# A change to a kernel

A Trainium2 kernel in Tile. Each change is traced through the code before it is run; then its result is given, and at the end why.

## The inputs

From the reference program:

~~~python
kernel_name = 'mk_conv_preact_d4_conv_nchw32_f53d75'
~~~

The reference program's inputs, by name, type and shape:

~~~text
x: float32 [8, 32, 256, 256]
L0_conv_w1: float32 [32, 32, 3, 3]
L0_conv_b1: float32 [32]
L0_conv_g1: float32 [32]
L0_conv_beta1: float32 [32]
L0_conv_w2: float32 [32, 32, 3, 3]
L0_conv_b2: float32 [32]
L0_conv_g2: float32 [32]
L0_conv_beta2: float32 [32]
L1_conv_t_grid: float32 [1, 256]
L1_conv_x_grid: float32 [1, 256]
L1_conv_wp1r: float32 [32, 32, 4]
L1_conv_wp1i: float32 [32, 32, 4]
L1_conv_wp2r: float32 [32, 32, 4]
L1_conv_wp2i: float32 [32, 32, 4]
L1_conv_wrr: float32 [32, 32, 4, 4]
L1_conv_wri: float32 [32, 32, 4, 4]
L2_conv_pn_g: float32 [32]
L2_conv_pn_b: float32 [32]
L2_conv_k1_ln_g: float32 [16]
L2_conv_k1_ln_b: float32 [16]
L2_conv_k1_ws: float32 [16, 128]
L2_conv_k1_wb: float32 [16, 16]
L2_conv_k1_bb: float32 [16]
L2_conv_k2_ln_g: float32 [16]
L2_conv_k2_ln_b: float32 [16]
L2_conv_k2_ws: float32 [16, 128]
L2_conv_k2_wb: float32 [16, 16]
L2_conv_k2_bb: float32 [16]
L2_conv_k3_ln_g: float32 [32]
L2_conv_k3_ln_b: float32 [32]
L2_conv_k3_ws: float32 [32, 256]
L2_conv_k3_wb: float32 [32, 32]
L2_conv_k3_bb: float32 [32]
L2_conv_k4_ln_g: float32 [32]
L2_conv_k4_ln_b: float32 [32]
L2_conv_k4_ws: float32 [32, 256]
L2_conv_k4_wb: float32 [32, 32]
L2_conv_k4_bb: float32 [32]
~~~

## The kernel

This version passes the check below. Parts that the changes do not touch are left out, as marked.

~~~python
import math
from contextlib import ExitStack, contextmanager
import numpy as np
import concourse.bass as bass
import concourse.tile as tile
from concourse import mybir
from concourse._compat import with_exitstack
F32 = mybir.dt.float32
F32R = mybir.dt.float32r
AF = mybir.ActivationFunctionType
ALU = mybir.AluOpType
AX = mybir.AxisListType
PSUM = bass.MemoryType.PSUM
DRAM = bass.MemoryType.DRAM
P = 128
NB = 8
NC = 32
H = W = 256
RB = 64
NPIX = RB * W
FD = 512
# ... lines 22 to 32 left out
class Ctx:
    def __init__(self, tc, ins, norms):
        self.tc = tc
        self.nc = tc.nc
        self.ins = ins
        self.norms = norms
    @contextmanager
    def layer(self, name):
        with self.tc.tile_pool(name=f"c{name}", bufs=1) as self.const, self.tc.tile_pool(name=f"s{name}", bufs=1) as self.stat:
            self.kept = {}
            yield
    def keep(self, name, pool=None):
        if name not in self.kept:
            src = self.ins[name]
            t = (pool or self.const).tile(list(src.shape), F32, name=f"k_{name}", tag=f"k_{name}", bufs=1)
            self.nc.sync.dma_start(t[:], src)
            if pool is not None:
                return t
            self.kept[name] = t
        return self.kept[name]
# ... lines 53 to 58 left out
def rsqrt_col(cx, out, var, eps, tag):
    nc = cx.nc
    n = out.shape[-1]
    ve = cx.stat.tile([P, n], F32, name="ve", tag=f"ve_{tag}", bufs=2)
    half = cx.stat.tile([P, n], F32, name="half", tag=f"half_{tag}", bufs=2)
    nc.vector.tensor_scalar(ve[:], var, eps, None, ALU.add)
    nc.gpsimd.memset(half[:], -0.5)
    nc.gpsimd.tensor_tensor(out, ve[:], half[:], ALU.pow)
def combine_stats(cx, psum, mv, avg, eps, scale, bias):
    nc = cx.nc
    s = lambda tag: cx.stat.tile([P, 1], F32, name=tag, tag=f"cs_{tag}", bufs=2)
# ... lines 70 to 78 left out
    nc.vector.scalar_tensor_tensor(bias, m[:], -1.0, scale, ALU.mult, ALU.mult)
def flat(ap):
    return ap.rearrange("p a b -> p (a b)")
def cut_factor(cx, work, psum, sq, n):
    nc = cx.nc
    ones = cx.keep("ones32")
    pq = psum.tile([P, 2, FD], F32, name="pq", tag="q")
    for t in range(n // FD):
        nc.tensor.matmul(pq[:, t, :], ones[:], sq[:, t * FD : (t + 1) * FD], start=True, stop=True)
    s = work.tile([P, 2 * FD], F32, name="cut", tag="cut")
    nc.vector.tensor_scalar(s[:, :n], flat(pq)[:, :n], 1.0 / RADIUS**2, 1.0, ALU.mult, ALU.max)
# ... lines 90 to 92 left out
def conv_and_cut(cx, work, psum, pad, wconv, bias, out_dram, bn):
    nc = cx.nc
    for g in range(16):
        acc = psum.tile([P, 2, FD], F32, name="acc", tag="acc")
        for tap in range(9):
            dy, dx = divmod(tap, 3)
            for t in range(2):
                r = 4 * g + 2 * t + dy
                nc.tensor.matmul(
                    acc[:, t, :],
# ... lines 103 to 107 left out
        sq = work.tile([P, 2 * FD], F32, name="sq", tag="sq", bufs=4)
        nc.scalar.activation(sq[:], flat(acc), AF.Square, bias=bias)
        s = cut_factor(cx, work, psum, sq, 2 * FD)
        v = work.tile([P, 2 * FD], F32, name="cv", tag="cv")
        nc.vector.scalar_tensor_tensor(v[:], flat(acc), bias, s[:], ALU.add, ALU.mult)
# ... lines 113 to 121 left out
def artanh_over(cx, work, psum, squares):
    nc = cx.nc
    gather = cx.keep("gather")
    q = psum.tile([P, 2, FD], F32, name="pn", tag="q")
    for t, sq in enumerate(squares):
        nc.tensor.matmul(
            q[:32, 0, :], gather[:, t, :], sq, start=t == 0, stop=t == len(squares) - 1
# ... lines 129 to 136 left out
    nc.scalar.activation(p[:], w[:], AF.Ln, bias=1.0)
    nc.scalar.activation(z[:], w[:], AF.Ln, bias=1.0, scale=-1.0)
# ... lines 139 to 150 left out
def first_pass(cx, x, v1):
    nc = cx.nc
    bn = cx.stat.tile([P, NB * 32, 6], F32, name="bn", tag="bn")
    vec = cx.keep("vec0")
    spread, halo, g8 = cx.keep("spread"), cx.keep("halo"), cx.keep("avg_gn")
    nc.scalar.preload_act_table_set(LOG_SET)
    with (
        cx.tc.tile_pool(name="padA", bufs=2) as padp,
        cx.tc.tile_pool(name="workA", bufs=2) as work,
        cx.tc.tile_pool(name="psA", bufs=2, space=PSUM) as psum,
    ):
        wconv = cx.keep("cw1", padp)
        for b in range(NB):
# ... lines 164 to 166 left out
            for lo, hi in zip(cuts, cuts[1:]):
                for rb in range(4):
                    a, z = max(lo, rb == 0), min(hi, RB + 2 - (rb == 3))
# ... lines 170 to 173 left out
            gs = cx.stat.tile([P, 32, 6], F32, name="gs", tag="gs", bufs=2)
            for t in range(32):
                nc.vector.bn_stats(gs[:, t, :], pad[:, 1 + 2 * t : 3 + 2 * t, 1 : W + 1])
            mv = cx.stat.tile([P, 2], F32, name="mv", tag="mv", bufs=2)
            nc.vector.bn_aggr(mv[:], gs[:])
            sb = cx.stat.tile([P, 2], F32, name="sb", tag="sb", bufs=2)
            combine_stats(cx, psum, mv, g8, GN_EPS, sb[:, 0:1], sb[:, 1:2])
            sc, nb = sb[:, 0:1], sb[:, 1:2]
            edge = pad[:, 0 : RB + 2 : RB + 1, 1 : W + 1]
            sq = work.tile([P, 2 * FD], F32, name="sq", tag="sq", bufs=4)
            nc.scalar.activation(
                sq[:, :FD].rearrange("p (a b) -> p a b", a=2), edge, AF.Square, bias=nb, scale=sc
            )
            f = artanh_over(cx, work, psum, [sq[:, :FD]])
# ... lines 188 to 190 left out
            for i, r in enumerate((0, RB + 1)):
# ... lines 192 to 195 left out
            for g in range(4):
                squares = []
                for i in range(4):
                    r = 1 + 16 * g + 4 * i
                    rows = pad[:, r : r + 4, 1 : W + 1]
                    sq = work.tile([P, 2 * FD], F32, name="sq", tag="sq", bufs=4)
                    nc.scalar.activation(
                        sq[:].rearrange("p (a b) -> p a b", a=4), rows, AF.Square, bias=nb, scale=sc
                    )
                    nc.vector.tensor_scalar(rows, rows, sc, nb, ALU.mult, ALU.add)
                    squares += [sq[:, :FD], sq[:, FD:]]
                f = artanh_over(cx, work, psum, squares)
                for i in range(4):
                    r = 1 + 16 * g + 4 * i
                    rows = pad[:, r : r + 4, 1 : W + 1]
# ... lines 211 to 215 left out
                    nc.vector.tensor_tensor(
                        rows, rows, flat(pf).rearrange("p (a b) -> p a b", a=4), ALU.mult
# ... lines 218 to 222 left out
def batch_norm(cx, bn, gamma, beta, tag):
    nc = cx.nc
    mv = cx.stat.tile([P, 2], F32, name="bmv", tag=f"bmv{tag}")
    nc.vector.bn_aggr(mv[:], bn[:])
    sb = cx.stat.tile([P, 2], F32, name="bsb", tag=f"bsb{tag}")
    with cx.tc.tile_pool(name=f"psBN{tag}", bufs=1, space=PSUM) as psum:
        combine_stats(cx, psum, mv, cx.keep("avg_bn"), BN_EPS, sb[:, 0:1], sb[:, 1:2])
    nc.vector.tensor_tensor(sb[:, 0:1], sb[:, 0:1], gamma, ALU.mult)
    nc.vector.scalar_tensor_tensor(sb[:, 1:2], sb[:, 1:2], gamma, beta, ALU.mult, ALU.add)
    return sb
def second_pass(cx, v1, sb, v2):
    nc = cx.nc
    bn = cx.stat.tile([P, NB * 32, 6], F32, name="bn", tag="bn")
    vec, halo = cx.keep("vec0"), cx.keep("halo")
    sc, tb = sb[:, 0:1], sb[:, 1:2]
    with (
        cx.tc.tile_pool(name="padB", bufs=2) as padp,
        cx.tc.tile_pool(name="workB", bufs=2) as work,
        cx.tc.tile_pool(name="psB", bufs=2, space=PSUM) as psum,
    ):
        wconv = cx.keep("cw2", padp)
        for b in range(NB):
            pad = padp.tile([P, RB + 2, W + 2], F32, name="pad", tag="pad")
            clear_border(cx, pad)
            rows = v1[b].rearrange("p (r w) -> p r w", w=W)
            nc.sync.dma_start(pad[32:128, 0, 1 : W + 1], rows[0:96, RB - 1, :])
            nc.sync.dma_start(pad[0:96, RB + 1, 1 : W + 1], rows[32:128, 0, :])
            for g in range(4):
                nc.sync.dma_start(
                    pad[:, 1 + 16 * g : 17 + 16 * g, 1 : W + 1], rows[:, 16 * g : 16 * g + 16, :]
                )
            def cut_relu(rows, n, k):
                as_rows = lambda t: t[:, :n].rearrange("p (a b) -> p a b", a=k)
                sq = work.tile([P, 2 * FD], F32, name="sq", tag="sq", bufs=4)
                nc.scalar.activation(as_rows(sq), rows, AF.Square, bias=tb, scale=sc)
                nc.scalar.activation(rows, rows, AF.Relu, bias=tb, scale=sc)
                return as_rows(cut_factor(cx, work, psum, sq, n))
            s = cut_relu(pad[:, 0 : RB + 2 : RB + 1, 1 : W + 1], FD, 2)
            for i, r in enumerate((0, RB + 1)):
# ... lines 262 to 265 left out
            for g in range(16):
                rows = pad[:, 1 + 4 * g : 5 + 4 * g, 1 : W + 1]
                s = cut_relu(rows, 2 * FD, 4)
                nc.vector.tensor_tensor(rows, rows, s, ALU.mult)
# ... lines 270 to 273 left out
def third_pass(cx, v2, sb, x, x1):
    nc = cx.nc
    norms = cx.norms.tile([P, NB, 2], F32, name="norm1", tag="norm1")
    gather, spread = cx.keep("gather"), cx.keep("spread")
    sc, tb = sb[:, 0:1], sb[:, 1:2]
    NT = 8
    CH = NT * FD
    with (
        cx.tc.tile_pool(name="workC", bufs=2) as work,
        cx.tc.tile_pool(name="psC", bufs=2, space=PSUM) as psum,
    ):
        def square_norms(src, bias, scale):
            q = psum.tile([32, FD], F32, name="q", tag="n")
            for i in range(NT // 2):
                sq = work.tile([P, 2 * FD], F32, name="sq", tag="sq", bufs=4)
                nc.scalar.activation(
                    sq[:], src[:, i * 2 * FD : (i + 1) * 2 * FD], AF.Square, bias=bias, scale=scale
                )
                for t in range(2):
                    k = 2 * i + t
                    nc.tensor.matmul(
                        q[:], gather[:, k, :], sq[:, t * FD : (t + 1) * FD], start=k == 0, stop=k == NT - 1
                    )
            return q
        def times(src, f):
            for i in range(NT // 2):
# ... lines 300 to 302 left out
                part = src[:, i * 2 * FD : (i + 1) * 2 * FD]
                nc.vector.tensor_tensor(part, part, flat(pf), ALU.mult)
        for b in range(NB):
            xin = x[b].rearrange("c (rb r) w -> rb c (r w)", rb=4)
            xout = x1[b].rearrange("c (rb r) w -> rb c (r w)", rb=4)
            gs = cx.stat.tile([P, 32, 6], F32, name="gs", tag="gs", bufs=2)
            for g in range(NPIX // CH):
                cols = slice(g * CH, (g + 1) * CH)
# ... lines 311 to 316 left out
                nc.scalar.activation(v[:], v[:], AF.Relu, bias=tb, scale=sc)
# ... lines 318 to 331 left out
                for t in range(NT):
                    nc.vector.bn_stats(gs[:, g * NT + t, :], xt[:, t * FD : (t + 1) * FD])
                nc.sync.dma_start(xout[:, :, cols], xt[:])
            mv = cx.stat.tile([P, 2], F32, name="mv", tag="mv", bufs=2)
            nc.vector.bn_aggr(mv[:], gs[:])
            combine_stats(
                cx, psum_view(psum), mv, cx.keep("avg_gn"), GN_EPS, norms[:, b, 0:1], norms[:, b, 1:2]
            )
    return norms
def psum_view(pool):
    class View:
        def tile(self, shape, dtype, name, tag):
            return pool.tile(shape, dtype, name=name, tag="f")
    return View()
def spread_norms(cx, norms):
    nc = cx.nc
    pick, quarter = cx.keep("pick"), cx.keep("quarter")
    out = cx.stat.tile([P, NB, 2, NC], F32, name="norm1s", tag="norm1s")
    with (
        cx.tc.tile_pool(name="spw", bufs=2) as work,
        cx.tc.tile_pool(name="spp", bufs=2, space=PSUM) as psum,
    ):
        for b in range(NB):
            d = work.tile([P, 2, NC], F32, name="d", tag="d")
            for i in range(2):
                nc.vector.tensor_scalar(d[:, i, :], pick[:], norms[:, b, i : i + 1], None, ALU.mult)
            p = psum.tile([P, 2 * NC], F32, name="p", tag="p")
            nc.tensor.matmul(p[:], quarter[:], flat(d), start=True, stop=True)
            nc.vector.tensor_copy(out[:, b].rearrange("p a c -> p (a c)"), p[:])
    return out
def laplace_forward(cx, x1, norms, scratch):
    nc = cx.nc
    KP = NC * M1
    with (
        cx.tc.tile_pool(name="g", bufs=1) as gp,
        cx.tc.tile_pool(name="wl", bufs=2) as work,
    ):
# ... lines 369 to 371 left out
        cosm, sinm, nsinm = (cx.keep(n, gp) for n in ("dft_cos", "dft_sin", "dft_nsin"))
        freq = cx.keep("dft_freq", gp)
        with cx.tc.tile_pool(name="pg", bufs=2, space=PSUM) as psum:
            for axis, grid in ((0, "L1_conv_x_grid"), (1, "L1_conv_t_grid")):
                zg = gp.tile([P, 3], F32, name="zg", tag=f"zg{axis}")
                nc.sync.dma_start(zg[:], cx.ins[grid][:, 0:3].to_broadcast([P, 3]))
# ... lines 378 to 381 left out
                BL = 2 * FD
                for blk in range(NC * KP // BL):
                    cols = slice(blk * BL, (blk + 1) * BL)
                    wr = work.tile([P, BL], F32, name="wr", tag="wr")
                    wi = work.tile([P, BL], F32, name="wi", tag="wi")
                    for t, part in ((wr, "r"), (wi, "i")):
                        src = cx.ins[f"L1_conv_wp{axis + 1}{part}"].rearrange("(o i) k p -> o (i k p)", o=1)
                        nc.sync.dma_start(t[:], src[:, cols].to_broadcast([P, BL]))
# ... lines 390 to 398 left out
                    for h in range(BL // FD):
                        hc = slice(h * FD, (h + 1) * FD)
# ... lines 401 to 405 left out
                        lo = blk * BL + h * FD
                        if axis == 0:
                            i0 = lo // KP
# ... lines 409 to 413 left out
                        else:
                            k = slice(lo // M2, (lo + FD) // M2)
# ... lines 416 to 418 left out
                            nc.scalar.copy(g2b[:, k, 1, :], re)
                            nc.scalar.mul(g2b[:, k, 0, :], im, -1.0)
        acc = gp.tile([NB * M1, 2, NC, 2, M2], F32, name="racc", tag="racc")
        nc.vector.memset(acc[:], 0.0)
        with (
            cx.tc.tile_pool(name="pz", bufs=1, space=PSUM) as psz,
            cx.tc.tile_pool(name="pt", bufs=2, space=PSUM) as pst,
        ):
            for i in range(NC):
# ... lines 428 to 430 left out
                nc.sync.dma_start(rr[:], cx.ins["res"][:, i])
                xn = work.tile([P, NB, SUB], F32, name="xn", tag="xn")
                nc.vector.tensor_tensor(
                    xn[:], xs[:, :, 0:W:2], norms[:, :, 0, i : i + 1].to_broadcast([P, NB, SUB]), ALU.mult
                )
                nc.vector.tensor_tensor(
                    xn[:], xn[:], norms[:, :, 1, i : i + 1].to_broadcast([P, NB, SUB]), ALU.add
# ... lines 438 to 448 left out
                half = NB // 2
                zt = zs.rearrange("p c k b m -> p b (c k) m")
                zf = pz.rearrange("p b (c m) -> p b c m", m=M1)
                nc.scalar.copy(zt[:, :half], zf[:, :half])
                nc.vector.tensor_copy(zt[:, half:], zf[:, half:])
                pt = pst.tile([NB * M1, NC * 2 * M2], F32, name="pt", tag="pt")
                for k in range(NC):
                    o = pt[:, k * 2 * M2 : (k + 1) * 2 * M2]
                    ik = i * NC + k
                    for c, g2 in enumerate((g2a, g2b)):
# ... lines 459 to 465 left out
                for c in range(2):
                    m = work.tile([NB * M1, NC * 2 * M2], F32, name="m", tag=f"m{c}")
                    a = acc[:, c].rearrange("p k c q -> p (k c q)")
                    nc.vector.tensor_tensor(m[:], pt[:], rr[:, c, :], ALU.mult)
                    nc.vector.tensor_tensor(a, a, m[:], ALU.add)
        res = gp.tile([NB * M1, 2, NC, M2], F32, name="res1", tag="res1")
        nc.vector.tensor_tensor(res[:, 0], acc[:, 0, :, 0, :], acc[:, 0, :, 1, :], ALU.subtract)
        nc.vector.tensor_tensor(res[:, 1], acc[:, 1, :, 0, :], acc[:, 1, :, 1, :], ALU.add)
        for c in range(2):
            nc.sync.dma_start(scratch[c], res[:, c].rearrange("p k q -> p (k q)"))
def laplace_inverse(cx, x1, scratch, x2):
    nc = cx.nc
    KP = NC * M1
    BL = 4
    with (
        cx.tc.tile_pool(name="c1", bufs=1) as cp,
        cx.tc.tile_pool(name="e", bufs=2) as ep,
        cx.tc.tile_pool(name="wi", bufs=2) as work,
        cx.tc.tile_pool(name="pu", bufs=3, space=PSUM) as psu,
        cx.tc.tile_pool(name="po", bufs=3, space=PSUM) as pso,
    ):
        poles = cx.keep("poles", cp)
        mask = cx.keep("mask_k", cp)
# ... lines 489 to 505 left out
        for axis, grid in ((0, "L1_conv_x_grid"), (1, "L1_conv_t_grid")):
            nc.sync.dma_start(zgrid[:, axis, :], cx.ins[grid].to_broadcast([P, W]))
        st = cp.tile([P, NB, NC, 6], F32, name="st2", tag="st2")
        for blk in range(NC // BL):
            for axis in range(2):
# ... lines 511 to 532 left out
                if axis == 0:
# ... lines 534 to 536 left out
                    nc.scalar.copy(e2[:, :, 1, :], e1[:, :, 0, :])
# ... lines 538 to 541 left out
            for j in range(BL):
# ... lines 543 to 545 left out
                for b in range(NB):
                    pu = psu.tile([P, 2, W], F32, name="pu", tag="pu")
                    for c, e in enumerate((ea, eb)):
                        nc.tensor.matmul(
                            flat(pu),
# ... lines 551 to 556 left out
                    nc.scalar.copy(us[:], pu[:])
# ... lines 558 to 563 left out
                    nc.vector.scalar_tensor_tensor(
                        xt[:, b, :], flat(po), 1.0 / (SUB * SUB), xt[:, b, :], ALU.mult, ALU.add
                    )
                    nc.vector.bn_stats(st[:, b, i, :], xt[:, b, :])
                nc.sync.dma_start(x2[:, i].rearrange("b (y t) w -> y b (t w)", t=2), xt[:])
        return row_norms(cx, cp, psu, st)
def row_norms(cx, pool, psum, st):
    nc = cx.nc
    avg, pick = cx.keep("avg_all", pool), cx.keep("pick")
# ... lines 573 to 576 left out
    s6 = st.rearrange("p b c s -> p (b c) s")
# ... lines 578 to 585 left out
    def average(src, out):
        p = psum.tile([P, 2, W], F32, name="pu", tag="pu")
        nc.tensor.matmul(p[:, 0, :n], avg[:], f2(src), start=True, stop=True)
        nc.vector.tensor_copy(f2(pm), p[:, 0, :n])
        pair = pm.rearrange("p b (g s) -> p (b g) s", s=2)
        o = out.rearrange("p b (g s) -> p (b g) s", s=2)
        for s in range(2):
            nc.vector.tensor_tensor(o[:, :, s], pair[:, :, 0], pair[:, :, 1], ALU.add)
        nc.vector.tensor_scalar(f2(out), f2(out), 0.5, None, ALU.mult)
    m, v = t("m"), t("v")
    average(mean, m)
    nc.vector.tensor_tensor(f2(dif), f2(mean), f2(m), ALU.subtract)
    nc.vector.tensor_tensor(f2(dif), f2(dif), f2(dif), ALU.mult)
    nc.vector.tensor_tensor(f2(var), f2(var), f2(dif), ALU.add)
    average(var, v)
    rs, nb = t("rs"), t("nb")
    rsqrt_col(cx, f2(rs), f2(v), GN_EPS, "r")
    nc.vector.scalar_tensor_tensor(f2(nb), f2(m), -1.0, f2(rs), ALU.mult, ALU.mult)
    out = cx.norms.tile([P, NB, 2], F32, name="norm2", tag="norm2")
    for k, src in enumerate((rs, nb)):
        nc.vector.tensor_tensor(pm[:], src[:], pick[:].unsqueeze(1).to_broadcast([P, NB, NC]), ALU.mult)
        nc.vector.tensor_reduce(out[:, :, k], pm[:], AX.X, ALU.add)
    return out
class Kan:
    def __init__(self, cx, k, pool, center, slot):
        nc = cx.nc
        self.w = cx.keep(f"kb{k}", pool)
        self.silu = cx.keep(f"ks{k}", pool)
        nc.vector.tensor_scalar(self.silu[:], self.silu[:], 0.5, None, ALU.mult)
        vec = cx.keep(f"kv{k}", pool)
        self.bias = vec[:, 1:2]
        t = lambda tag, n: pool.tile([P, n], F32, name=tag, tag=f"{tag}{k}")
        gam, rb, self.b2, self.nb2 = t("gam", 1), t("rb", 2), t("b2", 2), t("nb2", 2)
        nc.vector.tensor_scalar(gam[:], vec[:, 0:1], 1.75, None, ALU.mult)
        self.gam = gam[:]
        nc.vector.scalar_tensor_tensor(
            rb[:], vec[:, 2:3].to_broadcast([P, 2]), 1.75, cx.keep("grid", pool)[:], ALU.mult, ALU.subtract
        )
        nc.vector.tensor_scalar(self.b2[:], rb[:], 2.0, None, ALU.mult)
        nc.vector.scalar_tensor_tensor(self.nb2[:], rb[:], -1.0, rb[:], ALU.mult, ALU.mult)
# ... lines 626 to 635 stand in the diff
        cp, big, work = pool("cm", 1), pool("bm", 1), pool("wm", 2)
        pcmp, pacc, pq = (
            pool(name, bufs, space=PSUM) for name, bufs in (("pcmp", 1), ("pacc", 2), ("pq", 5))
        )
        bank = lambda: pq.tile([P, FD], F32, name="q", tag="q")
        center = {k: cx.keep(f"center_{k}", cp) for k in ("a", "b", "c")}
        kans = {
            k: Kan(cx, k, cp, center[lay], slot)
            for k, lay, slot in ((1, "b", 0), (2, "c", 1), (3, "a", 2), (4, "a", 3))
        }
        ident = cx.keep("ident", cp)
# ... lines 647 to 654 stand in the diff
        nc.vector.tensor_scalar(one_more[:, :, 1], norms[:, :, 1], kans[4].bias, None, ALU.add)
        nbc = cp.tile([P, NB], F32, name="nbc", tag="nbc")
        nc.vector.tensor_copy(nbc[:], norms[:, :, 1])
        pb = bank()
        nc.tensor.matmul(pb[:, :NB], center["a"][:], nbc[:], start=True, stop=True)
        by = cp.tile([P, NB], F32, name="by", tag="by")
        nc.vector.tensor_copy(by[:], pb[:, :NB])
        state = {}
        part = lambda t: slice(t * FD, (t + 1) * FD)
        tile_of = lambda tag, bufs, n=N: big.tile([P, n], F32, name=tag, tag=tag, bufs=bufs)
        def image(n):
            b, k = batches[n]
# ... lines 667 to 741 stand in the diff
            for i, half in enumerate(s[f"rs{m}"]):
                nc.tensor.matmul(rs[:], outof[g, m, :], half[g, :], start=i == 0, stop=i == 1)
            return rs
        def twice_silu(dst, src):
            th = work.tile([P, FD], F32, name="th", tag="th", bufs=2)
            nc.scalar.activation(th[:], src, AF.Tanh, scale=0.5)
            nc.vector.scalar_tensor_tensor(dst, th[:], 1.0, src, ALU.add, ALU.mult)
# ... lines 749 to 757 stand in the diff
                        p = 64 * h + 16 * g
                        nc.sync.dma_start(
                            rep[64 * h : 64 * h + 64, g, :],
                            tp[p : p + 16, :].unsqueeze(1).to_broadcast([16, 4, FD]),
                        )
                else:
                    nc.sync.dma_start(
                        rep[:, g, :], tp[32 * g : 32 * g + 32, :].unsqueeze(1).to_broadcast([32, 4, FD])
                    )
            return rep
        def fast_kan(m, rep, silu):
            kan = kans[m + 1]
# ... lines 770 to 776 stand in the diff
                    nc.tensor.matmul(
# ... lines 778 to 802 stand in the diff
            rs = deviations(s, 4, t)
            y = s["x"][:, part(t)]
            nc.vector.scalar_tensor_tensor(y, y, pn[:, 0:1], rs[:], ALU.mult, ALU.mult)
# ... lines 806 to 813 stand in the diff
                for f in range(2):
                    p = 32 * rb + 16 * f
# ... lines 816 to 830 stand in the diff
            def first(t):
                return prepare(s, 0, t, s["yb"][:, part(t)])
            def second(t, rep):
# ... lines 834 to 873 stand in the diff
        def map_3(n):
            s = state[n]
            def first(t):
                return prepare(s, 2, t, s["x"][:, part(t)])
            def second(t, rep):
                acc = fast_kan(2, rep, s["sy"][:, part(t)])
                z = work.tile([P, FD], F32, name="z", tag="z", bufs=8)
                nc.vector.scalar_tensor_tensor(z[:], acc[:], kans[3].bias, s["aa"][:, part(t)], ALU.add, ALU.add)
                s.setdefault("z", []).append(z)
            return first, second
        def map_4(n):
            s = state[n]
# ... lines 886 to 898 stand in the diff
                nc.sync.dma_start(xr[:], xin[:, :, at])
                nc.vector.tensor_scalar(
                    xr[:], xr[:], one_more[:, b, 0:1], one_more[:, b, 1:2], ALU.mult, ALU.add
                )
                acc = fast_kan(3, rep, s["z"][t][:])
                nc.vector.tensor_tensor(xr[:], acc[:], xr[:], ALU.add)
                if at.start == 0:
                    state["gs"] = cx.stat.tile([P, NPIX // FD, 6], F32, name="gs", tag="gs", bufs=2)
                gs = state["gs"]
                nc.vector.bn_stats(gs[:, at.start // FD, :], xr[:])
                nc.sync.dma_start(x3[b][:, at], xr[:])
                if at.stop == NPIX:
                    mv = cx.stat.tile([P, 2], F32, name="mv", tag="mv", bufs=2)
                    nc.vector.bn_aggr(mv[:], gs[:])
                    combine_stats(
                        cx, bank_view, mv, cx.keep("avg_gn"), GN_EPS, out_norms[:, b, 0:1], out_norms[:, b, 1:2]
                    )
            return first, second
# ... lines 917 to 953 stand in the diff
        drain(0)
    return out_norms
def binary_pattern(cx, x3, norms, out):
    nc = cx.nc
    R = 8
    n = R * W
    with cx.tc.tile_pool(name="wp", bufs=2) as work:
        for b in range(NB):
            rows = x3[b].rearrange("p (r w) -> p r w", w=W)
            dst = out[b].rearrange("c (rb r) w -> rb c (r w)", rb=4)
            for k in range(RB // R):
                raw = work.tile([P, R + 2, W], F32, name="raw", tag="raw")
                lo, hi = k * R - 1, k * R + R + 1
                if k == 0:
                    nc.gpsimd.memset(raw[0:32, 0, :], 0.0)
                    nc.sync.dma_start(raw[32:128, 0, :], rows[0:96, RB - 1, :])
                if hi > RB:
                    nc.gpsimd.memset(raw[96:128, R + 1, :], 0.0)
                    nc.sync.dma_start(raw[0:96, R + 1, :], rows[32:128, 0, :])
                a, z = max(lo, 0), min(hi, RB)
                nc.sync.dma_start(raw[:, a - lo : z - lo, :], rows[:, a:z, :])
                v = work.tile([P, R + 2, W + 2], F32, name="v", tag="v")
                nc.gpsimd.memset(v[:, :, 0:1], 0.0)
                nc.gpsimd.memset(v[:, :, W + 1 : W + 2], 0.0)
                nc.vector.tensor_scalar(
                    v[:, :, 1 : W + 1], raw[:], norms[:, b, 0:1], norms[:, b, 1:2], ALU.mult, ALU.add
                )
                if k == 0:
                    nc.gpsimd.memset(v[0:32, 0, 1 : W + 1], 0.0)
                if hi > RB:
                    nc.gpsimd.memset(v[96:128, R + 1, 1 : W + 1], 0.0)
                acc = work.tile([P, R, W], F32, name="acc", tag="acc")
                first = True
                for dy, dx, near, far in ((1, 1, 128, 1), (1, 0, 64, 2), (1, -1, 32, 4), (0, 1, 16, 8)):
                    s = work.tile([P, R + 1, W + 2], F32, name="s", tag="s", bufs=3)
                    r0 = 0 if dy else 1
                    c0, c1 = (0, W + 1) if dx == 1 else (1, W + 1) if dx == 0 else (1, W + 2)
                    d = s[:, r0 : R + 1, c0:c1]
# ... lines 992 to 995 left out
                    here = s[:, 1 : R + 1, 1 : W + 1]
                    there = s[:, 1 - dy : R + 1 - dy, 1 - dx : W + 1 - dx]
                    t = acc if first else work.tile([P, R, W], F32, name="t", tag="t")
                    nc.vector.scalar_tensor_tensor(
                        t[:], here, float(near) / far, there, ALU.mult, ALU.subtract
                    )
                    if not first:
                        nc.vector.scalar_tensor_tensor(acc[:], t[:], float(far), acc[:], ALU.mult, ALU.add)
                    first = False
                fa = acc.rearrange("p r w -> p (r w)")
                nc.vector.tensor_scalar(fa, fa, 15.0, 1.0 / 255.0, ALU.add, ALU.mult)
                nc.vector.tensor_tensor(acc[:], acc[:], raw[:, 1 : R + 1, :], ALU.add)
                nc.sync.dma_start(dst[:, :, k * n : (k + 1) * n], fa)
@with_exitstack
def layers(ctx: ExitStack, tc: tile.TileContext, ins, out):
    dram = ctx.enter_context(tc.tile_pool(name="dram", bufs=1, space=DRAM))
    cx = Ctx(tc, ins, ctx.enter_context(tc.tile_pool(name="norms", bufs=1)))
# ... lines 1013 to 1015 left out
    with cx.layer("0"):
        vec = cx.keep("vec0")
        v1, v2 = image("v1_", [P, NPIX]), image("v2_", [P, NPIX])
        bn = first_pass(cx, ins["x"], v1)
        sb = batch_norm(cx, bn, vec[:, 1:2], vec[:, 2:3], 1)
        bn = second_pass(cx, v1, sb, v2)
        sb = batch_norm(cx, bn, vec[:, 4:5], vec[:, 5:6], 2)
        norms = third_pass(cx, v2, sb, ins["x"], x1)
# ... lines 1024 to 1026 left out
    with cx.layer("1"):
        laplace_forward(cx, x1, spread_norms(cx, norms), scratch)
        norms = laplace_inverse(cx, x1, scratch, x2)
    tc.strict_bb_all_engine_barrier()
    x3 = image("x3_", [P, NPIX])
    with cx.layer("2"):
        norms = mixing(cx, x2, norms, x3)
    tc.strict_bb_all_engine_barrier()
    binary_pattern(cx, x3, norms, out)
def _constants():
# ... lines 1037 to 1040 left out
    out = {"ident": np.eye(P, dtype=f), "ones32": same(p // 32)}
# ... lines 1042 to 1044 left out
    into = np.zeros((P, 5, 32), f)
    for m, (lay, row) in enumerate((("b", 0), ("c", 8), ("a", 16), ("a", 20), ("a", 24))):
        into[p, m, row + blocks[lay]] = 1.0 / np.sum(blocks[lay] == 0)
    out["into"] = into
    out["outof"] = np.ascontiguousarray(np.tile((into > 0).astype(f).transpose(2, 1, 0), (4, 1, 1)))
# ... lines 1050 to 1071 left out
def _block_diagonal(blocks, where):
    out = np.zeros((P, blocks.shape[0], P), np.float32)
    for rows, cols in where:
        out[np.ix_(rows, range(blocks.shape[0]), cols)] = blocks.transpose(1, 0, 2)
    return out
def _laid_out(a):
# ... lines 1078 to 1101 left out
    for k, (feat, block) in feature.items():
        ws, wb = a[f"L2_conv_k{k}_ws"], a[f"L2_conv_k{k}_wb"]
        o, i = wb.shape
        here = block[:, None] == block[None, :]
        at = np.nonzero(here)
        basis = np.zeros((32, 32, NGRID), np.float32)
        basis[at] = ws.reshape(o, i, NGRID)[feat[at[1]], feat[at[0]]]
        out[f"kb{k}"] = basis.reshape(32, 32, 2, 4).transpose(0, 3, 2, 1).reshape(P, 2, 32)
        line = np.zeros((32, 32), np.float32)
        line[at] = wb[feat[at[1]], feat[at[0]]]
        silu = np.zeros((P, P), np.float32)
        for g in range(4):
            into = 32 * g + q
            silu[np.ix_(q // 16 * 64 + 16 * g + q % 16 if k == 2 else into, into)] = line
# ... lines 1116 to 1121 left out
def kernel(**inputs):
# ... lines 1123 to 1127 left out
    ins = {k: nc.dram_tensor(f"in_{k}", v.shape, F32, kind="ExternalInput").ap() for k, v in arrays.items()}
    out = nc.dram_tensor("out_0", (NB, NC, H, W), F32, kind="ExternalOutput").ap()
    with tile.TileContext(nc) as tc:
        layers(tc, ins, out)
    r = run_bass_kernel_spmd(nc, [{f"in_{k}": v for k, v in arrays.items()}], core_ids=[0])
    return r.results[0]["out_0"]
~~~

## The check

Each version is built for the chip and then run in the instruction-level simulator with its race detector on. The run must end, and the outputs must be finite and agree with the reference within bounds. A version can fail by a data race, a semaphore race, a deadlock, NaN or inf, wrong values, a read of memory that it has not written, or a refusal by the build. The simulator fills memory that was never written with NaN and refuses most reads of bytes that still belong to an earlier tile. Tile gives a tile its slot at its first write; tiles of one tag take their slots in the order in which the code first writes them, while other ready work may be reordered; a deadlock over slots is found when the kernel is built. The race detector takes semaphore waits and drains, with what follows from them, as order. Queue order serves between TensorE's matmuls and transposes, except in the row-tile case below; on another engine it does not order a compute instruction's write after an earlier compute instruction's read, whatever the distance. It also counts as data races, when nothing orders them, two engines on one PSUM bank and 32-partition quadrant, reads included; two matmuls from different row tiles of one tiling mode into one bank and quadrant; and two Pool instructions in which different Q7 cores both read or both write the same 16 partitions, the cores being counted from each operand's start partition. A wait on an engine's compute instruction covers its earlier compute instructions. Most reads of SBUF or PSUM bytes last written under another tensor's name are refused, padding included.

## Change 1, to the kernel above

~~~diff
--- before.py
+++ after.py
@@ -626,10 +626,11 @@
         self.center, self.slot = center, slot
 def mixing(cx, x2, norms, x3):
     nc = cx.nc
-    out_norms = cx.norms.tile([P, NB, 2], F32, name="norm3", tag="norm3")
+    out_norms = cx.stat.tile([P, NB, 2], F32, name="norm3", tag="norm3")
     NT = 4
     N = NT * FD
     MAPS = 5
+    SQ = 7
     batches = [(b, k) for b in range(NB) for k in range(NPIX // N)]
     with ExitStack() as stack:
         pool = lambda name, bufs, **k: stack.enter_context(cx.tc.tile_pool(name=name, bufs=bufs, **k))
@@ -647,8 +648,9 @@
         pn = cx.keep("pn", cp)
         into = cx.keep("into", cp)
         outof = cp.tile([P, MAPS, P], F32R, name="outof_r", tag="outof_r")
-        with cx.tc.tile_pool(name="sel", bufs=1) as once:
-            nc.vector.tensor_copy(outof[:], cx.keep("outof", once)[:])
+        stage = flat(work.tile([P, 4, FD], F32, name="ar", tag="ar", bufs=2))[:, : MAPS * P]
+        nc.sync.dma_start(stage, cx.ins["outof"].rearrange("p m q -> p (m q)"))
+        nc.vector.tensor_copy(flat(outof), stage)
         eps = cx.fill("ln_eps", LN_EPS)
         one_more = cp.tile([P, NB, 2], F32, name="res2", tag="res2")
         nc.vector.tensor_scalar(one_more[:, :, 0], norms[:, :, 0], 1.0, None, ALU.add)
@@ -667,75 +669,70 @@
             return b, slice(k * N, (k + 1) * N)
         live = lambda i: 0 <= i < len(batches)
         def load_x(n):
-            if not live(n):
-                return
             b, cols = image(n)
             state[n] = {"x": tile_of("x", 2)}
             xin = x2[b].rearrange("c (rb r) w -> rb c (r w)", rb=4)
             nc.sync.dma_start(state[n]["x"][:], xin[:, :, cols])
-        def centered(cmp, slot, first, last, srcs, mats, dsts, bias=None):
-            squares = []
-            for src, mat, dst in zip(srcs, mats, dsts):
-                pc = bank()
-                nc.tensor.matmul(pc[:], mat, src, start=True, stop=True)
-                sq = work.tile([P, FD], F32, name="sq", tag="sq", bufs=5)
-                if bias is None:
-                    nc.scalar.activation(sq[:], pc[:], AF.Square)
-                    if dst is not None:
-                        nc.scalar.copy(dst, pc[:])
-                else:
-                    nc.scalar.activation(sq[:], pc[:], AF.Square, bias=bias)
-                    nc.scalar.activation(dst, pc[:], AF.Identity, bias=bias)
-                squares.append(sq)
-            for t, sq in enumerate(squares):
-                nc.tensor.matmul(
-                    cmp[32 * t : 32 * t + 32, :],
-                    into[:, slot, :],
-                    sq[:],
-                    start=first,
-                    stop=last,
-                )
-        def group(n, m):
-            if not live(n):
-                return
+        def centered(src, mat, dst, bias=None):
+            pc = bank()
+            nc.tensor.matmul(pc[:], mat, src, start=True, stop=True)
+            sq = work.tile([P, FD], F32, name="sq", tag="sq", bufs=SQ)
+            if bias is None:
+                nc.scalar.activation(sq[:], pc[:], AF.Square)
+                nc.scalar.copy(dst, pc[:])
+            else:
+                nc.scalar.activation(sq[:], pc[:], AF.Square, bias=bias)
+                nc.scalar.activation(dst, pc[:], AF.Identity, bias=bias)
+            return sq
+        def norm(n, m, t):
             s = state[n]
             if m == 4:
                 b, _ = batches[n]
-                src = [s["x"][:, part(t)] for t in range(NT)]
-                mat = work.tile([P, P], F32, name="cy", tag="cy", bufs=2)
-                nc.vector.tensor_scalar(mat[:], center["a"][:], norms[:, b, 0:1], None, ALU.mult)
-                mat, bias, dst = mat[:], by[:, b : b + 1], src
+                if t == 0:
+                    s["cy"] = work.tile([P, P], F32, name="cy", tag="cy", bufs=2)
+                    nc.vector.tensor_scalar(s["cy"][:], center["a"][:], norms[:, b, 0:1], None, ALU.mult)
+                x = s["x"][:, part(t)]
+                sq = centered(x, s["cy"][:], x, by[:, b : b + 1])
             elif m == 3:
-                src = [t[:] for t in s["z"]]
-                mat, bias, dst = center["a"][:], None, [None] * NT
+                z = s["z"][t]
+                pc = work.tile([P, FD], F32, name="pc", tag="pc", bufs=8)
+                s.setdefault("pc", []).append(pc)
+                sq = centered(z[:], center["a"][:], pc[:])
+                twice_silu(z[:], z[:])
             else:
                 if m == 1:
-                    s["yt"] = tile_of("yt", 1)
-                    for t in range(NT):
-                        to_columns(s["yd"], t, s["yt"][:, part(t)])
-                src = s[("yb", "yt", "x")[m]]
-                src = [src[:, part(t)] for t in range(NT)]
-                mat, bias, dst = center["bca"[m]][:], None, src
-            first = "cmp" not in state
-            if first:
-                state["cmp"] = pcmp.tile([P, FD], F32, name="cmp", tag="cmp")
-                state["todo"] = []
-            last = m == 4 or (m == 3 and not live(n + 2))
-            centered(state["cmp"], m, first, last, src, [mat] * NT, dst, bias)
-            state["todo"].append((s, m))
+                    if t == 0:
+                        s["yt"] = tile_of("yt", 1)
+                    to_columns(s["yd"][:, part(t % 2)], s["yt"][:, part(t)])
+                x = s[("yb", "yt", "x")[m]][:, part(t)]
+                sq = centered(x, center["bca"[m]][:], x)
+            squares = s.setdefault(f"sq{m}", [])
+            squares.append(sq)
+            if t == NT - 1:
+                todo = state["todo"]
+                if todo[0] == (n, m):
+                    state["cmp"] = pcmp.tile([P, FD], F32, name="cmp", tag="cmp")
+                for i, sq in enumerate(squares):
+                    nc.tensor.matmul(
+                        state["cmp"][32 * i : 32 * i + 32, :],
+                        into[:, m, :],
+                        sq[:],
+                        start=todo[0] == (n, m),
+                        stop=todo[-1] == (n, m),
+                    )
         def session():
-            if "cmp" not in state:
+            if not state["todo"]:
                 return
-            cmp = state.pop("cmp")
-            r = work.tile([P, FD], F32, name="r", tag="r", bufs=1)
+            cmp = state["cmp"]
+            r = work.tile([P, FD], F32, name="sq", tag="sq", bufs=SQ)
             nc.scalar.activation(r[:], cmp[:], AF.Ln, bias=eps[:])
             nc.scalar.activation(r[:], r[:], AF.Exp, scale=-0.5)
-            hi = work.tile([P, FD], F32R, name="hi", tag="hi")
-            lo = work.tile([P, FD], F32R, name="lo", tag="lo")
+            hi = work.tile([P, FD], F32R, name="hi", tag="hi", bufs=1)
+            lo = work.tile([P, FD], F32R, name="lo", tag="lo", bufs=1)
             nc.vector.tensor_copy(hi[:], r[:])
             nc.vector.tensor_tensor(lo[:], r[:], hi[:].bitcast(F32), ALU.subtract)
-            for s, m in state.pop("todo"):
-                s[f"rs{m}"] = (hi, lo)
+            for n, m in state["todo"]:
+                state[n][f"rs{m}"] = (hi, lo)
         def deviations(s, m, t):
             rs = bank()
             g = slice(32 * t, 32 * t + 32)
@@ -749,9 +746,9 @@
         def prepare(s, m, t, pc, interleaved=False):
             kan = kans[m + 1]
             rs = deviations(s, m, t)
-            tp = work.tile([P, FD], F32, name="tp", tag="tp", bufs=4)
+            tp = work.tile([P, FD], F32, name="tp", tag="tp", bufs=3)
             nc.vector.scalar_tensor_tensor(tp[:], pc, kan.gam, rs[:], ALU.mult, ALU.mult)
-            rep = work.tile([P, 4, FD], F32, name="rep", tag="rep", bufs=2)
+            rep = work.tile([P, 4, FD], F32, name="rep", tag="rep", bufs=3)
             for g in range(4):
                 if interleaved:
                     for h in range(2):
@@ -770,7 +767,7 @@
             acc = pacc.tile([P, FD], F32, name="acc", tag="acc")
             nc.tensor.matmul(acc[:], kan.silu[:], silu, start=True, stop=False)
             for h in range(2):
-                ar = work.tile([P, 4, FD], F32, name="ar", tag="ar", bufs=3)
+                ar = rep if h else work.tile([P, 4, FD], F32, name="ar", tag="ar", bufs=2)
                 nc.vector.scalar_tensor_tensor(ar[:], rep[:], kan.b2[:, h : h + 1], rep[:], ALU.add, ALU.mult)
                 nc.scalar.activation(ar[:], ar[:], AF.Exp, bias=kan.nb2[:, h : h + 1], scale=-1.0)
                 for g in range(4):
@@ -778,25 +775,13 @@
                         acc[32 * g : 32 * g + 32, :], kan.w[:, h, :], ar[:, g, :], start=False, stop=h == 1
                     )
             return acc
-        def block(t):
-            return 4 * (t // 2), 64 * (t % 2)
-        as_d = lambda x: x[:].rearrange("p (s h w) -> p s h w", s=2, h=8)
-        def to_columns(src, t, dst):
-            r, w = block(t)
-            pt = bank().rearrange("p (i w) -> p i w", i=4)
+        def to_columns(src, dst):
+            pt = bank()
             for i in range(4):
-                for h in range(2):
-                    nc.tensor.matmul(
-                        pt[64 * h : 64 * h + 64, i, :],
-                        as_d(src)[:, h, r + i, w : w + 64],
-                        ident[:],
-                        start=True,
-                        stop=True,
-                    )
-            nc.scalar.copy(dst, flat(pt))
+                at = slice(i * P, (i + 1) * P)
+                nc.tensor.transpose(pt[:, at], src[:, at], ident[:])
+            nc.scalar.copy(dst, pt[:])
         def map_y(n, t):
-            if not live(n):
-                return
             s = state[n]
             if t == 0:
                 s["sy"] = tile_of("sy", 2)
@@ -806,8 +791,6 @@
             nc.vector.tensor_scalar(y, y, pn[:, 1:2], None, ALU.add)
             twice_silu(s["sy"][:, part(t)], y)
         def to_b(n, name, src):
-            if not live(n):
-                return
             d = state[n][name] = tile_of(name, 1)
             to = d[:].rearrange("p (f rb w) -> p f rb w", f=2, rb=4)
             for rb in range(4):
@@ -816,15 +799,14 @@
                     nc.gpsimd.dma_start(
                         to[:, f, rb, :], state[n][src][p : p + 16, :].rearrange("p (h w) -> p h w", h=8)
                     )
-        def to_d(n, name, src, tag):
-            if not live(n):
-                return
-            d = state[n][name] = tile_of(tag, 1)
+        as_d = lambda x: x.rearrange("p (q s w) -> p q s w", s=2, w=64)
+        def to_d(dst, src, half):
+            rows = slice(8 * half, 8 * half + 8)
             for x in range(2):
                 for h in range(2):
                     nc.gpsimd.dma_start(
-                        as_d(d)[64 * x : 64 * x + 64, h],
-                        state[n][src][h::2, :].rearrange("p (h x w) -> p h x w", h=8, x=2)[:, :, x, :],
+                        as_d(dst[:])[64 * x : 64 * x + 64, :, h],
+                        src[h::2, :].rearrange("p (q x w) -> p q x w", x=2, w=64)[:, rows, x],
                     )
         def map_1(n):
             s = state[n]
@@ -834,40 +816,44 @@
                 if t == 0:
                     s["aa"] = tile_of("aa", 1)
                 acc = fast_kan(0, rep, s["sb"][:, part(t)])
-                ab = work.tile([P, 2, W], F32, name="ab", tag="ab", bufs=2)
-                nc.scalar.activation(flat(ab), acc[:], AF.Identity, bias=kans[1].bias)
+                ab = work.tile([P, FD], F32, name="ev", tag="ev", bufs=4)
+                nc.scalar.activation(ab[:], acc[:], AF.Identity, bias=kans[1].bias)
                 for i in range(2):
                     p = 32 * (2 * (t % 2) + i) + 16 * (t // 2)
-                    nc.gpsimd.dma_start(s["aa"][p : p + 16, :], ab[:, i, :])
+                    nc.gpsimd.dma_start(s["aa"][p : p + 16, :], ab[:, i * W : (i + 1) * W])
             return first, second
         def map_2(n):
             s = state[n]
             def first(t):
-                st = work.tile([P, FD], F32, name="st", tag="st", bufs=3)
-                to_columns(s["sd"], t, st[:])
+                if t % 2 == 0:
+                    s["sd"] = big.tile([P, N // 2], F32, name="sd", tag="sd", bufs=2)
+                    to_d(s["sd"], s["sy"], t // 2)
+                st = work.tile([P, FD], F32, name="ev", tag="ev", bufs=4)
+                to_columns(s["sd"][:, part(t % 2)], st[:])
                 return prepare(s, 1, t, s["yt"][:, part(t)], interleaved=True), st
             def second(t, made):
                 rep, st = made
-                if t == 0:
-                    s["dd"] = tile_of("D", 1)
+                if t % 2 == 0:
+                    s["dd"] = big.tile([P, N // 2], F32, name="dd", tag="dd", bufs=1)
                 dd, aa = s["dd"], s["aa"]
                 acc = fast_kan(1, rep, st[:])
-                dt = work.tile([P, 4, P], F32, name="dt", tag="dt", bufs=2)
-                nc.scalar.activation(flat(dt), acc[:], AF.Identity, bias=kans[2].bias)
-                pt = bank().rearrange("p (i w) -> p i w", i=4)
+                dt = work.tile([P, FD], F32, name="ev", tag="ev", bufs=4)
+                nc.scalar.activation(dt[:], acc[:], AF.Identity, bias=kans[2].bias)
+                pt = bank()
                 for i in range(4):
-                    nc.tensor.transpose(pt[:, i, :], dt[:, i, :], ident[:])
-                r, w = block(t)
+                    at = slice(i * P, (i + 1) * P)
+                    nc.tensor.transpose(pt[:, at], dt[:, at], ident[:])
+                here = as_d(dd[:, part(t % 2)])
+                back = pt[:].rearrange("p (i g s w) -> p s i g w", g=4, s=2, w=16)
                 for h in range(2):
-                    d = as_d(dd)[:, h, r : r + 4, w : w + 64].rearrange("p i (g w) -> p i g w", g=4)
-                    nc.vector.tensor_copy(d, pt.rearrange("p i (g s w) -> p s i g w", g=4, s=2)[:, h])
+                    nc.vector.tensor_copy(here[:, :, h].rearrange("p i (g w) -> p i g w", g=4), back[:, h])
                 if t % 2:
                     for x in range(2):
                         for h in range(2):
-                            to = aa[h::2, :].rearrange("p (h x w) -> p h x w", h=8, x=2)
+                            to = aa[h::2, :].rearrange("p (q x w) -> p q x w", x=2, w=64)
                             nc.gpsimd.dma_start(
-                                to[:, r : r + 4, x, :],
-                                as_d(dd)[64 * x : 64 * x + 64, h, r : r + 4, :],
+                                to[:, 4 * t - 4 : 4 * t + 4, x],
+                                as_d(dd[:])[64 * x : 64 * x + 64, :, h],
                                 accum_op=ALU.add,
                             )
             return first, second
@@ -886,13 +872,7 @@
             b, cols = image(n)
             xin = x2[b].rearrange("c (rb r) w -> rb c (r w)", rb=4)
             def first(t):
-                z = s["z"][t]
-                pc = bank()
-                nc.tensor.matmul(pc[:], center["a"][:], z[:], start=True, stop=True)
-                ps = work.tile([P, FD], F32, name="ps", tag="ps", bufs=2)
-                nc.scalar.copy(ps[:], pc[:])
-                twice_silu(z[:], z[:])
-                return prepare(s, 3, t, ps[:])
+                return prepare(s, 3, t, s["pc"][t][:])
             def second(t, rep):
                 at = slice(cols.start + t * FD, cols.start + (t + 1) * FD)
                 xr = work.tile([P, FD], F32, name="xr", tag="xr", bufs=2)
@@ -917,37 +897,47 @@
         class bank_view:
             def tile(shape, dtype, name, tag):
                 return bank().rearrange("p (a b) -> p a b", a=2)
-        AHEAD = 2
+        AHEAD = 3
         waiting = []
         def drain(left):
             while len(waiting) > left:
                 second, t, made = waiting.pop(0)
                 second(t, made)
+        def yd(n, half):
+            s = state[n]
+            s["yd"] = big.tile([P, N // 2], F32, name="yd", tag="yd", bufs=1)
+            to_d(s["yd"], s["x"], half)
+        beside = {i: [] for i in range(4 * NT)}
+        for i, d, f, *args in (
+            *((t, 1, map_y, t) for t in range(NT)),
+            (3, 1, to_b, "yb", "x"),
+            (3, 1, yd, 0),
+            *((6 + t // 2, 1, norm, 0, t) for t in range(NT)),
+            (7, 1, to_b, "sb", "sy"),
+            *((8 + t, 1, norm, 1, t) for t in range(2)),
+            (9, 1, yd, 1),
+            *((10 + t, 1, norm, 1, 2 + t) for t in range(2)),
+            *((11 + (t + 1) // 2, 1, norm, 2, t) for t in range(NT)),
+            (11, 2, load_x),
+            *((13 + t // 2, 2, norm, 4, t) for t in range(NT)),
+            *((12 + t, 0, norm, 3, t) for t in range(NT)),
+        ):
+            beside[i].append((d, f, args))
         for n in range(-2, len(batches) + 1):
-            beside = {
-                (1, 0): [lambda: map_y(n + 1, 0)],
-                (1, 1): [lambda: map_y(n + 1, 1)],
-                (1, 2): [lambda: map_y(n + 1, 2)],
-                (1, 3): [lambda: map_y(n + 1, 3), lambda: to_b(n + 1, "yb", "x")],
-                (2, 2): [lambda: to_b(n + 1, "sb", "sy")],
-                (3, 0): [lambda: to_d(n + 1, "sd", "sy", "sd")],
-                (3, 1): [lambda: group(n + 1, 0)],
-                (3, 2): [lambda: to_d(n + 1, "yd", "x", "D")],
-                (4, 0): [lambda: load_x(n + 2), lambda: group(n + 1, 2)],
-                (4, 1): [lambda: group(n + 1, 1)],
-                (4, 2): [lambda: group(n, 3)],
-                (4, 3): [lambda: group(n + 2, 4), session],
-            }
-            for m, make in ((1, map_1), (2, map_2), (3, map_3), (4, map_4)):
-                i = n - (m == 4)
+            state["todo"] = [(n + d, m) for m, d in ((0, 1), (1, 1), (2, 1), (4, 2), (3, 0)) if live(n + d)]
+            for m, make in enumerate((map_1, map_2, map_3, map_4)):
+                i = n - (m == 3)
                 if live(i):
                     first, second = make(i)
                 else:
                     drain(0)
                 for t in range(NT):
                     made = first(t) if live(i) else None
-                    for f in beside.get((m, t), ()):
-                        f()
+                    for d, f, args in beside[NT * m + t]:
+                        if live(n + d):
+                            f(n + d, *args)
+                    if NT * m + t == 4 * NT - 1:
+                        session()
                     if live(i):
                         waiting.append((second, t, made))
                         drain(AHEAD)
~~~

### Trace

1. Hunks in diff order.
   - `out_norms` moves from pool `norms` to `cx.stat`; `SQ = 7` is added.
   - `outof` is staged through an `ar` slot instead of pool `sel`.
   - `centered`/`group` become per-tile `centered`/`norm`. `sq` has 7 slots and also serves for `r`; `hi` and `lo` have one slot each.
   - `tp` goes 4 to 3 and `rep` 2 to 3. `ar` goes 3 to 2, and its second half is in place in `rep`.
   - `to_columns`, `to_d` and `as_d` get a new q/s/w layout. `sd`, `yd` and `dd` are half size.
   - `ab`, `st` and `dt` share tag `ev` with 4 slots. `ps` is replaced by `pc` with 8 slots.
   - `AHEAD` goes 2 to 3; `beside` is a table over 16 indices; `todo` is built in advance.

2. Space. `work` before, in KiB: sq 10, cy 1, r 2, hi/lo 8, th 4, tp 8, rep 16, ar 24, ab 4, st 6, dt 4, z 16, ps 4, xr 4 = 111. After: sq 14, cy 1, hi/lo 4, th 4, tp 6, rep 24, ar 16, ev 8, z 16, pc 16, xr 4 = 113. `big` before: x 16, sy 16 and six tags of 8 (yt, yb, sb, sd, D, aa) = 80. After: x 16, sy 16, yt/yb/sb/aa 32, sd 8, yd 4, dd 4 = 80. The removed `sel` pool took 2560 bytes on top of them, against 2048 added. Space does not grow. PSUM stays at 1+2+5 = 8 banks.

3. Staging. `MAPS * P` is 640 columns of a 2048-column slot, and `ins["outof"]` is [128, 5, 128]. The DMA writes exactly the columns that the copy reads.

4. Do the `sq` slots run out? First writes run: norm 0 at indices 6 and 7 (released after its fourth), norm 1 at 8 to 11, norm 2 at 11, 12, 12, 13, norm 4 at 13, 13, 14, 14, norm 3 at 12, 13, 14, 15. At 13, norm 2 holds 4 and norm 3 one: 5. At 14, norm 4 holds 4 and norm 3 two: 6. At 15, norm 3 holds 4, and then `r` comes. The peak is 6 of 7, and slots come from a free pool.

5. Accumulation in `cmp`. `todo` order is m = 0, 1, 2, 4, 3; completion indices are 7, 11, 13, 14, 15. So `todo[0]` really issues first and `todo[-1]` last. For n = -2 the list is [(0,4)], with both flags on one group. For n = len-1 it is [(n,3)]; for n = len it is empty and `session` returns. Each 32-row output is its own quadrant, so `start=` in one does not clear another (the Trainium skill's PSUM page gives the zero region as bank by written quadrants).

6. `hi`/`lo` with one slot. Readers are `deviations` calls in `first(t)` and `map_y`, all traced before `session()` at index 15; the `second` calls that follow use `rep`, not `rs`. `rs4` for batch n+1 comes from the session at n-1 and is read at n. No later reader of the old pair exists.

7. `rep` with three slots and `AHEAD = 3`. At a steady step three entries wait and `first(t)` makes a fourth `rep`. Does its write block the oldest `second`? That `second` needs `ar`, `acc` and at most an `ev` or `z`; none of these depends on the fourth `rep`. Other ready work can go ahead, the oldest `rep` is released after its last matmul, and the fourth follows.

8. `ev` with four slots. Order: ab0, st0, ab1, st1, ab2, st2, ab3, st3, dt0. Before dt0, st0 to st3 fill all four. `dt0` is written after `acc` is complete, and `st0` is last read by the opening matmul `kan.silu`, so its slot is free by then. ab3 and st3 wait only for an earlier `ab` DMA. There is no cycle.

9. In-place `ar = rep if h`. The h = 0 half reads `rep` before the h = 1 `scalar_tensor_tensor` overwrites it elementwise; tile tracking orders that, and the following Exp and matmuls read the new contents.

10. Layout. `to_d` writes 8 values of q for each half; `norm` 1 and `first` use `part(t % 2)`, so tile t covers q = 4t..4t+3. Transposing 128 columns (s, w) gives partition 64s+w, as the removed 64-row matmuls did. The way back splits (g s w) and places it at q, s, (g w). The accumulate uses q = `4*t-4 : 4*t+4`, which is 0..8 at t = 1 and 8..16 at t = 3. These agree. The 64-pixel chunks remain aligned.

11. Lifetimes. yd half 0 is made at 3 and read at 8 and 9; half 1 is made at 9, after that read and before norm 2 overwrites x at 11. `load_x(n+2)` at 11 follows `first(3)` of map 3. `sb` for n+1 at 7 follows the last map 1 second at 6. z0 is made at the end of 11 and read at 12; z3 is made at the end of 14 and read at 15. `pc` holds two batches of four. All hold.

12. `out_norms`. It is now `cx.stat.tile(...)`, and `cx.stat` is opened by `with ... tile_pool(name=f"s{name}", bufs=1) as self.stat` in `layer`. `layers` does `with cx.layer("2"): norms = mixing(...)`, which closes c2 and s2, then a barrier, then `binary_pattern(cx, x3, norms, out)`. That function reads `norms[:, b, 0:1], norms[:, b, 1:2]` for b = 0..7. Before the change the tile lay in `norms`, entered on the outer stack and open to the end. Now its pool is closed before the first of these reads.

13. Who owns those bytes then? `binary_pattern` opens `wp`, about 100 KiB: raw 2x10240, v 2x10320, acc 2x8192, s 3x9288, t 2x8192. c2 and s2 began just above `norms`, the same base that `wp` gets; the visible `const` and `stat` tiles are small (`avg_gn` 512 bytes, `gs` 2x768, columns). The 64 bytes of norm3 thus fall inside the range of the `wp` tiles, very likely within `raw`. For b = 0, k = 0, `raw` is filled by memset and DMA before the `tensor_scalar` that reads `norms`. The scalar pointer then reads bytes last written under another name, or given up by their pool. A hold of the space until those reads would instead form a slot cycle, since they also need `raw`; the printed lines do not show that handling.

14. Weighing. The rewritten pipeline closes in every place traced; its tightest point is `ev`, closed by the early release of `st0`. The one fault is certain in lifetime: norm3 is read after layer "2" has closed. The forecast is a refused read of memory belonging to another tile, with a build-time slot deadlock as the lesser alternative.

Verdict before the run: it reads memory that it has not written, or goes out of bounds (chance of passing: 5 in 100).

### Result

The version deadlocked.

~~~text
DeadlockException: Deadlock detected!
  line 1120, in kernel: with tile.TileContext(nc) as tc:
~~~

## Trying a fix

Steps 12 and 13 name the fault, with the deadlock as alternative: at line 1120, where `TileContext` is built, `norm3` likely keeps its `s2` bytes until `binary_pattern` reads them, while `raw`, which those same reads need, waits for the bytes. `out_norms` needs the outer `norms` pool.

~~~diff
--- before.py
+++ after.py
@@ -627,5 +627,5 @@
 def mixing(cx, x2, norms, x3):
     nc = cx.nc
-    out_norms = cx.stat.tile([P, NB, 2], F32, name="norm3", tag="norm3")
+    out_norms = cx.norms.tile([P, NB, 2], F32, name="norm3", tag="norm3")
     NT = 4
     N = NT * FD
~~~

The `norms` pool stays open through `binary_pattern`, so `raw` no longer waits for `norm3`. Its 64 bytes stood there before the change, so space returns to a known total. The risk is a second fault hidden in the new pipeline: `rep` with three slots under `AHEAD = 3`, `ev` with four and `sq` with seven. Recounting the first writes finds no cycle there, so passing is more likely than not. Chance of passing: 80 in 100.

The patched version passed the check.

The pass confirms that the pool of `norm3` was the fault, and that the new pipeline's slot counts hold; which `wp` tile met its bytes is not shown, and the patched version was not run on a chip. The patch cures the fault and gives up only the move to `cx.stat`. The space of pool `norms` returns to what it was, but `work` is still 113 KiB against 111, with `sel` gone.

## Why change 1 failed

A tile's release depends on all its accessors, in whichever function they stand, and closing its pool does not replace them; slot deadlocks are found at build, as the check states. The pool scopes in the code decide the rest. Before the change `cx.norms`, entered on the outer stack in `layers` and open past `binary_pattern`, kept the space of `norm3` from being offered to `wp`.

On a chip. The build stops while the instructions are being ordered, so no program exists and nothing reaches a chip.

The trace in hindsight. Steps 12 and 13 found the right line and the likely cycle, but step 14 chose the wrong way for it to show. Step 13's sentence that the scalar pointer "then reads bytes last written under another name, or given up by their pool" is false, since the build never gets that far. Step 13 also wrote that a hold of the space "would instead form a slot cycle, since they also need `raw`", then left it open, and step 14 made it the lesser alternative. The assumption was that closing the pool gives the bytes up at once, although Tile traces the late reads too.

Step 2 holds: `work` grows by 2 KiB, less than the 2560 bytes of the dropped `sel`. The conclusions of steps 3 to 11 agree with the pass of the patched version, which leaves those lines unchanged. Step 7's sentence that the oldest `second` needs "`ar`, `acc` and at most an `ev` or `z`" is false, though: in `map_2` it also needs a `bank()` and, at even `t`, a `dd`, and in `map_4` an `xr` and at times `gs` and `mv`. The pass shows that these close no cycle either.

To carry over. When a change moves a returned tile to another pool, check that the new pool's `with` block encloses the last read. If it does not, a later pool may need the same space while the tile's own last reader needs that pool's tiles, which is a deadlock at build.
